# A change to a kernel

A Trainium2 kernel in Tile for eight cores. Each change is traced through the code before it is run; then its result is given, and at the end why.

## The inputs

From the reference program:

~~~python
kernel_name = 'mk_xattn_ffn_d1_seqx_r2_866993'
~~~

The reference program's inputs, by name, type and shape, before any split over the cores:

~~~text
x: bfloat16 [8, 512, 512]
ctx_1024: bfloat16 [8, 77, 512]
L0_xattn_Wq: bfloat16 [512, 512]
L0_xattn_bq: bfloat16 [512]
L0_xattn_Wk: bfloat16 [512, 512]
L0_xattn_bk: bfloat16 [512]
L0_xattn_Wv: bfloat16 [512, 512]
L0_xattn_bv: bfloat16 [512]
L0_ffn_W_qkv: bfloat16 [512, 1536]
L0_ffn_b_qkv: bfloat16 [1536]
L0_ffn_W_gate: bfloat16 [512, 8]
L0_ffn_b_gate: bfloat16 [8]
L0_ffn_W_experts: bfloat16 [8, 512, 512]
L0_ffn_b_experts: bfloat16 [8, 512]
~~~

## The kernel

This version passes the check below.

~~~python
import concourse.bass as bass
from concourse import mybir
from concourse.libnrt import (
    PhysicalAddress,
    get_dma_mask_from_physical,
    logical_to_physical_core_id,
)
from concourse.masks import make_identity
BF = mybir.dt.bfloat16
F32 = mybir.dt.float32
ACT = mybir.ActivationFunctionType
OP = mybir.AluOpType
AX = mybir.AxisListType
ENG = mybir.EngineType
GROUP = [list(range(8))]
CORES = ("core_a", "core_b", "hbm")
D, S, E, H, NE = 512, 512, 77, 16, 8
EPS = 1e-5
def input_shard_spec():
    return {"x": (CORES, None, None), "ctx_1024": (CORES, None, None)}
BOUND = 60.0
def fallback(tc, nc, psum, wk, att, q2T, k2T, vaug, blk, ident, scale):
    qm = wk.tile([128, 128], BF, name="fqm", bufs=1)
    mx = wk.tile([128, 1], F32, name="fmx", bufs=1)
    pr = wk.tile([128, S], BF, name="fpr", bufs=1)
    pT = wk.tile([128, 4, 128], BF, name="fpT", bufs=1)
    ri = wk.tile([128, 1], F32, name="fri", bufs=1)
    with tc.For_i(0, 4, 1) as qt, tc.For_i(0, 4, 1) as g:
        for j in range(4):
            sc = psum.tile([128, S], F32, name="fsc", tag="sc")
            tp = psum.tile([128, 4, 128], BF, name="ftp", tag="po0")
            po = psum.tile([128, 33], F32, name="fpo", tag="po1")
            nc.vector.tensor_scalar(qm[:], q2T[:, bass.ds(g, 1), bass.ds(qt * 128, 128)].squeeze(1), blk[:, j : j + 1], None, OP.mult)
            nc.tensor.matmul(sc[:], qm[:], k2T[:, bass.ds(g, 1), :].squeeze(1), start=True, stop=True)
            nc.vector.tensor_reduce(mx[:], sc[:], axis=AX.X, op=OP.max)
            nc.vector.tensor_scalar(mx[:], mx[:], -scale, None, OP.mult)
            nc.scalar.activation(pr[:], sc[:], ACT.Exp, bias=mx[:], scale=scale)
            for kt in range(4):
                nc.tensor.transpose(tp[:, kt, :], pr[:, kt * 128 : (kt + 1) * 128], ident[:])
            nc.vector.tensor_copy(pT[:], tp[:])
            for kt in range(4):
                nc.tensor.matmul(
                    po[:], pT[:, kt, :], vaug[:, kt, bass.ds(g * 4 + j, 1), :].squeeze(1), start=(kt == 0), stop=(kt == 3)
                )
            nc.vector.reciprocal(ri[:], po[:, 32:33])
            nc.vector.tensor_scalar(
                att[:, bass.ds(qt, 1), bass.ds(g * 128 + j * 32, 32)].squeeze(1), po[:, 0:32], ri[:], None, OP.mult
            )
def kernel(tc, ins, outs):
    nc = tc.nc
    out = outs[0]
    x_d = ins["x"][0]
    ext_d = ins["ctx_1024"][0]
    def wt(ap):
        return ap.rearrange("(t p) f -> p t f", p=128)
    with (
        tc.sbuf_pool(name="const", bufs=1) as cst,
        tc.sbuf_pool(name="wts", bufs=1) as wp,
        tc.sbuf_pool(name="act", bufs=1) as ap_,
        tc.sbuf_pool(name="work", bufs=2) as wk,
        tc.sbuf_pool(name="es", bufs=3) as esp,
    ):
        x = ap_.tile([128, 4, D], BF, name="x")
        xr = wt(x_d)
        for t in range(4):
            (nc.scalar if t == 1 else nc.sync).dma_start(out=x[:, t, :], in_=xr[:, t, :])
        wq = wp.tile([128, 4, D], BF, name="wq")
        wkk = wp.tile([128, 4, D], BF, name="wkk")
        ext = wp.tile([E, D], BF, name="ext")
        wv = wp.tile([128, 4, D], BF, name="wv")
        wqkv = wp.tile([128, 4, 3 * D], BF, name="wqkv")
        wg = wp.tile([128, 4, NE], BF, name="wg")
        we = wp.tile([128, NE, 4, D], BF, name="we")
        rows = wp.tile([12, 128], BF, name="rows")
        bvb = cst.tile([128, D], BF, name="bvb")
        bv2b = cst.tile([128, D], BF, name="bv2b")
        bgb = cst.tile([128, NE], BF, name="bgb")
        bex = cst.tile([NE, D], BF, name="bex")
        ident = cst.tile([128, 128], BF, name="ident")
        make_identity(nc, ident[:])
        nc.sync.dma_start(out=wq[:], in_=wt(ins["L0_xattn_Wq"][:, :]))
        nc.gpsimd.dma_start(out=rows[0:4, :], in_=ins["L0_xattn_bq"][:].rearrange("(a b) -> a b", b=128))
        nc.gpsimd.dma_start(out=rows[4:12, :], in_=ins["L0_ffn_b_qkv"][0 : 2 * D].rearrange("(a b) -> a b", b=128))
        nc.sync.dma_start(out=wkk[:], in_=wt(ins["L0_xattn_Wk"][:, :]))
        nc.sync.dma_start(out=ext[:], in_=ext_d)
        nc.sync.dma_start(out=wv[:], in_=wt(ins["L0_xattn_Wv"][:, :]))
        nc.sync.dma_start(out=bvb[:], in_=ins["L0_xattn_bv"][:].partition_broadcast(128))
        nc.sync.dma_start(out=wg[:], in_=wt(ins["L0_ffn_W_gate"][:, :]))
        nc.sync.dma_start(out=bgb[:], in_=ins["L0_ffn_b_gate"][:].partition_broadcast(128))
        wqkv_d = wt(ins["L0_ffn_W_qkv"][:, :])
        for j in (2, 1, 0):
            nc.sync.dma_start(out=wqkv[:, :, j * D : (j + 1) * D], in_=wqkv_d[:, :, j * D : (j + 1) * D])
        nc.sync.dma_start(out=bv2b[:], in_=ins["L0_ffn_b_qkv"][2 * D : 3 * D].partition_broadcast(128))
        nc.sync.dma_start(out=bex[:], in_=ins["L0_ffn_b_experts"][:, :])
        for e in range(NE):
            nc.sync.dma_start(out=we[:, e], in_=wt(ins["L0_ffn_W_experts"][e]))
        zt = cst.tile([128, S], BF, name="zt")
        nc.vector.memset(zt[:], 0.0)
        negh = cst.tile([128, 4], F32, name="negh")
        nc.vector.memset(negh[:], -0.5)
        iota8 = cst.tile([128, NE], F32, name="iota8")
        nc.gpsimd.iota(iota8[:], pattern=[[1, NE]], base=0, channel_multiplier=0, allow_small_or_imprecise_dtypes=True)
        blk = cst.tile([128, 4], F32, name="blk")
        nc.gpsimd.memset(blk[:], 1.0)
        nc.gpsimd.affine_select(
            out=blk[:], in_=blk[:], pattern=[[-32, 4]], base=0, channel_multiplier=1, compare_op=OP.is_ge, fill=0.0
        )
        nc.gpsimd.affine_select(
            out=blk[:], in_=blk[:], pattern=[[32, 4]], base=31, channel_multiplier=-1, compare_op=OP.is_ge, fill=0.0
        )
        ones = cst.tile([128, 1], F32, name="ones")
        nc.gpsimd.memset(ones[:], 1.0)
        vaug = ap_.tile([128, 4, H, 33], BF, name="vaug")
        nc.gpsimd.memset(vaug[:, :, :, 32:33], 1.0)
        dmy = cst.tile([128, 1], F32, name="dmy")
        xb = ap_.tile([128, 4, D], BF, name="xb", tag="xb")
        x1 = ap_.tile([128, 4, D], BF, name="x1")
        h = ap_.tile([128, 4, D], BF, name="h", tag="h")
        hT = ap_.tile([128, 4, S], BF, name="hT")
        h2 = ap_.tile([128, 4, D], BF, name="h2")
        h2T = ap_.tile([128, 4, S], BF, name="h2T")
        x1b = ap_.tile([128, 4, D], BF, name="x1b", tag="xb")
        att = ap_.tile([128, 4, D], BF, name="att", tag="vtok")
        q2T = ap_.tile([128, 4, S], BF, name="q2T", tag="qT")
        k2T = ap_.tile([128, 4, S], BF, name="k2T", tag="h")
        hs = ap_.tile([128, NE, 4, S], BF, name="hs")
        cb = ap_.tile([128, NE, S], BF, name="cb")
        cT = wk.tile([NE, 4, 128], BF, name="cT", bufs=1)
        flag = wk.tile([1, 1], mybir.dt.int32, name="flag", bufs=1)
        with tc.manual_schedule(engines={ENG.PE, ENG.Activation, ENG.DVE, ENG.Pool}):
            with tc.psum_pool(name="psA", bufs=1) as psA:
                def tpt():
                    return psA.tile([128, 4, 128], BF, name="tp", tag="tp", bufs=2)
                def mmt():
                    return psA.tile([128, S], F32, name="mm", tag="mm", bufs=4)
                nc.scalar.activation(dmy[:], negh[:, 0:1], ACT.Exp)
                wu = mmt()
                for i in range(9):
                    nc.tensor.matmul(wu[:], zt[:, :128], zt[:], start=True, stop=True)
                st = wk.tile([128, 4, 6], F32, name="st", bufs=1)
                mv = wk.tile([128, 4, 2], F32, name="mv", bufs=1)
                sd = wk.tile([128, 4], F32, name="sd", bufs=1)
                xm = wk.tile([128, 1], F32, name="xm", bufs=1)
                rs = wk.tile([128, 4], F32, name="rs", bufs=1)
                wkT = wp.tile([128, 4, D], BF, name="wkT")
                extT = wp.tile([128, 4, E], BF, name="extT")
                bT = cst.tile([128, 12], F32, name="bT")
                def bn(t):
                    nc.vector.bn_stats(st[:, t, :], x[:, t, :])
                def agg(t):
                    nc.vector.bn_aggr(mv[:, t, :], st[:, t, :])
                    nc.vector.tensor_scalar(sd[:, t : t + 1], mv[:, t, 1:2], EPS, None, OP.add)
                def rstd(q):
                    nc.gpsimd.tensor_tensor(rs[:, q], sd[:, q], negh[:, q], OP.pow)
                def norm(t):
                    nc.vector.tensor_scalar(
                        h[:, t, :], x[:, t, :], mv[:, t, 0:1], rs[:, t : t + 1], OP.subtract, OP.mult
                    )
                def warm(n):
                    for _ in range(n):
                        nc.tensor.matmul(wu[:], zt[:, :128], zt[:], start=True, stop=True)
                def transp(src, dstT, t, dve=False):
                    tp = tpt()
                    for c in range(4):
                        nc.tensor.transpose(tp[:, c, :], src[:, t, c * 128 : (c + 1) * 128], ident[:])
                    if dve:
                        nc.vector.tensor_copy(dstT[:, :, t * 128 : (t + 1) * 128], tp[:])
                    else:
                        nc.scalar.copy(dstT[:, :, t * 128 : (t + 1) * 128], tp[:])
                def wk_tr(hh):
                    tp = tpt()
                    for a in range(4):
                        nc.tensor.transpose(tp[:, a, :], wkk[:, a, hh * 128 : (hh + 1) * 128], ident[:])
                    nc.scalar.copy(wkT[:, hh, :], tp[:].rearrange("p a b -> p (a b)"))
                bn(0)
                bn(1)
                jk = wk.tile([128, D], BF, name="jk")
                nc.scalar.activation(jk[:], x[:, 3, :], ACT.Copy, accum_out=xm[:])
                agg(0)
                rstd(slice(0, 1))
                bn(2)
                agg(1)
                rstd(slice(1, 2))
                norm(0)
                transp(h, hT, 0)
                nc.vector.tensor_scalar(mv[:, 3, 0:1], xm[:], 1.0 / D, None, OP.mult)
                nc.vector.tensor_scalar(xm[:], xm[:], -1.0 / D, None, OP.mult)
                jk = wk.tile([128, D], BF, name="jk")
                nc.scalar.activation(jk[:], x[:, 3, :], ACT.Square, bias=xm[:], accum_out=mv[:, 3, 1:2])
                agg(2)
                rstd(slice(2, 3))
                norm(1)
                warm(1)
                transp(h, hT, 1)
                nc.vector.tensor_scalar(sd[:, 3:4], mv[:, 3, 1:2], 1.0 / D, EPS, OP.mult, OP.add)
                rstd(slice(3, 4))
                norm(2)
                norm(3)
                warm(1)
                transp(h, hT, 2)
                tpb = psA.tile([128, 12], BF, name="tpb", tag="tp", bufs=2)
                nc.tensor.transpose(tpb[:], rows[:], ident[:12, :12])
                transp(h, hT, 3, dve=True)
                nc.vector.tensor_copy(bT[:], tpb[:])
                kx = wk.tile([128, 4, E], BF, name="kx", bufs=1)
                qT = ap_.tile([128, 4, S], BF, name="qT", tag="qT")
                for c in range(4):
                    pq = mmt()
                    for a in range(4):
                        nc.tensor.matmul(
                            pq[:], wq[:, a, c * 128 : (c + 1) * 128], hT[:, a, :], start=(a == 0), stop=(a == 3)
                        )
                    nc.vector.tensor_scalar(qT[:, c, :], pq[:], bT[:, c : c + 1], None, OP.add)
                    wk_tr(c)
                    if c == 2:
                        tp = tpt()
                        for a in range(4):
                            nc.tensor.transpose(tp[:, a, :E], ext[:, a * 128 : (a + 1) * 128], ident[:E, :E])
                        nc.scalar.copy(extT[:], tp[:, :, :E])
                pk = psA.tile([128, 4, E], F32, name="pk", tag="mm", bufs=4)
                for hh in range(4):
                    for a in range(4):
                        nc.tensor.matmul(
                            pk[:, hh, :], wkk[:, a, hh * 128 : (hh + 1) * 128], extT[:, a, :],
                            start=(a == 0), stop=(a == 3),
                        )
                nc.scalar.copy(kx[:], pk[:])
                vext = wk.tile([E, D], BF, name="vext", bufs=1)
                vtok = ap_.tile([128, 4, D], BF, name="vtok", tag="vtok")
                sself = wk.tile([128, 4], F32, name="sself", bufs=1)
                mx = wk.tile([128, 4], F32, name="mx", bufs=1)
                nm = wk.tile([128, 4], F32, name="nm", bufs=1)
                e0 = wk.tile([128, 4], F32, name="e0", bufs=1)
                ee = wk.tile([128, 4, E], BF, name="ee", bufs=1)
                ssum = wk.tile([128, 4], F32, name="ssum", bufs=1)
                rr = wk.tile([128, 4], F32, name="rr", bufs=1)
                dg = wk.tile([128, 4, 128], BF, name="dg", bufs=1)
                eT = wk.tile([E, 4, 128], BF, name="eT", bufs=1)
                ps_s = [None, None]
                def scores(i):
                    ps_s[i] = psA.tile([128, 2, E], F32, name="ps_s", tag="ss", bufs=2)
                    pps = []
                    for t in (2 * i, 2 * i + 1):
                        pp = mmt()
                        pps.append(pp)
                        for hh in range(4):
                            lw = qT[:, hh, t * 128 : (t + 1) * 128]
                            nc.tensor.matmul(ps_s[i][:, t % 2, :], lw, kx[:, hh, :], start=(hh == 0), stop=(hh == 3))
                            nc.tensor.matmul(pp[:], lw, wkT[:, hh, :], start=(hh == 0), stop=(hh == 3))
                    return pps
                def self_score(t, pp):
                    jk = wk.tile([128, D], BF, name="jk")
                    nc.vector.tensor_tensor_reduce(
                        out=jk[:], in0=pp[:], in1=h[:, t, :], op0=OP.mult, op1=OP.add, scale=1.0, scalar=0.0,
                        accum_out=sself[:, t : t + 1],
                    )
                def softmax(i):
                    q = slice(2 * i, 2 * i + 2)
                    nc.vector.tensor_reduce(mx[:, q], ps_s[i][:], axis=AX.X, op=OP.max)
                    nc.vector.tensor_tensor(mx[:, q], mx[:, q], sself[:, q], OP.max)
                    nc.vector.tensor_tensor(e0[:, q], sself[:, q], mx[:, q], OP.subtract)
                    nc.vector.tensor_scalar(nm[:, q], mx[:, q], -1.0, None, OP.mult)
                    nc.scalar.activation(e0[:, q], e0[:, q], ACT.Exp)
                    for t in (2 * i, 2 * i + 1):
                        nc.scalar.activation(
                            ee[:, t, :], ps_s[i][:, t % 2, :], ACT.Exp, bias=nm[:, t : t + 1],
                            accum_out=ssum[:, t : t + 1],
                        )
                    for t in (2 * i, 2 * i + 1):
                        nc.vector.tensor_scalar(dg[:, t, :], ident[:], e0[:, t : t + 1], None, OP.mult)
                    nc.vector.tensor_tensor(ssum[:, q], ssum[:, q], e0[:, q], OP.add)
                    nc.vector.reciprocal(rr[:, q], ssum[:, q])
                def e_tr(i):
                    tp = tpt()
                    for t in (2 * i, 2 * i + 1):
                        nc.tensor.transpose(tp[:E, t % 2, :], ee[:, t, :], ident[:])
                    nc.vector.tensor_copy(eT[:, 2 * i : 2 * i + 2, :], tp[:E, 0:2, :])
                def v_tok(t):
                    pv = mmt()
                    for a in range(4):
                        nc.tensor.matmul(
                            pv[:], hT[:, a, t * 128 : (t + 1) * 128], wv[:, a, :], start=(a == 0), stop=(a == 3)
                        )
                    nc.scalar.copy(vtok[:, t, :], pv[:])
                xs = wk.tile([128, 4], F32, name="xs", bufs=1)
                sq = wk.tile([128, 4], F32, name="sq", bufs=1)
                lg = wk.tile([128, 4, NE], F32, name="lg", bufs=1)
                for t in range(4):
                    nc.gpsimd.tensor_tensor(xb[:, t, :], x[:, t, :], bvb[:], OP.add)
                def x1_mm(t):
                    px = mmt()
                    nc.tensor.matmul(px[:], dg[:, t, :], vtok[:, t, :], start=True, stop=False)
                    nc.tensor.matmul(px[:], eT[:, t, :], vext[:], start=False, stop=True)
                    return px
                def x1_ev(t, px):
                    nc.vector.scalar_tensor_tensor(
                        x1[:, t, :], px[:], rr[:, t : t + 1], xb[:, t, :], OP.mult, OP.add,
                        accum_out=xs[:, t : t + 1],
                    )
                def x1_stat(t):
                    nc.vector.tensor_scalar(xs[:, t : t + 1], xs[:, t : t + 1], -1.0 / D, None, OP.mult)
                    jk = wk.tile([128, D], BF, name="jk")
                    nc.scalar.activation(
                        jk[:], x1[:, t, :], ACT.Square, bias=xs[:, t : t + 1], accum_out=sq[:, t : t + 1]
                    )
                def x1_var(t):
                    nc.vector.tensor_scalar(sd[:, t : t + 1], sq[:, t : t + 1], 1.0 / D, EPS, OP.mult, OP.add)
                def x1_norm(t):
                    nc.vector.tensor_scalar(
                        h2[:, t, :], x1[:, t, :], xs[:, t : t + 1], rs[:, t : t + 1], OP.add, OP.mult
                    )
                def x1_bn(t):
                    nc.vector.bn_stats(st[:, t, :], x1[:, t, :])
                def x1_bn_norm(t):
                    nc.vector.tensor_scalar(
                        h2[:, t, :], x1[:, t, :], mv[:, t, 0:1], rs[:, t : t + 1], OP.subtract, OP.mult
                    )
                def gate_mm(i):
                    pg = psA.tile([128, 2, NE], F32, name="pg", tag="ss", bufs=2)
                    for t in (2 * i, 2 * i + 1):
                        for a in range(4):
                            nc.tensor.matmul(
                                pg[:, t % 2, :], h2T[:, a, t * 128 : (t + 1) * 128], wg[:, a, :],
                                start=(a == 0), stop=(a == 3),
                            )
                    return pg
                def gate_ev(i, pg):
                    nc.vector.tensor_tensor(
                        lg[:, 2 * i : 2 * i + 2, :], pg[:], bgb[:].unsqueeze(1).to_broadcast([128, 2, NE]), OP.add
                    )
                def v_ops(pool, t, eng):
                    cell = {}
                    def mm(a):
                        if a == 0:
                            cell["pv"] = pool.tile(
                                [128, D], F32, name="pv2", tag="mm" if pool is psA else "pm", bufs=4 if pool is psA else 2
                            )
                        nc.tensor.matmul(
                            cell["pv"][:], h2T[:, a, t * 128 : (t + 1) * 128], wqkv[:, a, 2 * D :],
                            start=(a == 0), stop=(a == 3),
                        )
                        if a == 3:
                            src = cell["pv"][:].rearrange("p (h d) -> p h d", d=32)
                            if eng is nc.scalar:
                                eng.copy(vaug[:, t, :, 0:32], src)
                            else:
                                eng.tensor_copy(vaug[:, t, :, 0:32], src)
                    return [(lambda a=a: mm(a)) for a in range(4)]
                mq = wk.tile([128, 2, 4], F32, name="mq", bufs=1)
                def qk_ops(pool, c, j, lo=0, hi=S):
                    cell = {}
                    def mm(a):
                        if a == 0:
                            cell["pq"] = pool.tile(
                                [128, S], F32, name="pq2", tag="mm" if pool is psA else "pm", bufs=4 if pool is psA else 2
                            )
                        pq = cell["pq"]
                        nc.tensor.matmul(
                            pq[:, lo:hi], wqkv[:, a, j * D + c * 128 : j * D + (c + 1) * 128], h2T[:, a, lo:hi],
                            start=(a == 0), stop=(a == 3),
                        )
                        if a == 3 and pool is not psA:
                            qk_ev(c, j, pq, lo, hi)
                    return cell, [(lambda a=a: mm(a)) for a in range(4)]
                def qk_ev(c, j, pq, lo, hi):
                    nc.vector.tensor_scalar(
                        (q2T, k2T)[j][:, c, lo:hi], pq[:, lo:hi], bT[:, 4 + 4 * j + c : 5 + 4 * j + c], None, OP.add
                    )
                def qk_abs(c, j):
                    nc.vector.tensor_reduce(
                        mq[:, j, c : c + 1], (q2T, k2T)[j][:, c, :], axis=AX.X, op=OP.max, apply_absolute_value=True
                    )
                pp = scores(0)
                self_score(0, pp[0])
                self_score(1, pp[1])
                softmax(0)
                v_tok(0)
                v_tok(1)
                e_tr(0)
                pe_ = mmt()
                for a in range(4):
                    nc.tensor.matmul(pe_[:E, :], extT[:, a, :], wv[:, a, :], start=(a == 0), stop=(a == 3))
                nc.scalar.copy(vext[:], pe_[:E, :])
                px = [x1_mm(0), x1_mm(1)]
                x1_ev(0, px[0])
                x1_stat(0)
                x1_ev(1, px[1])
                x1_bn(1)
                x1_var(0)
                agg(1)
                rstd(slice(0, 2))
                pp = scores(1)
                self_score(2, pp[0])
                x1_norm(0)
                x1_bn_norm(1)
                self_score(3, pp[1])
                softmax(1)
                v_tok(2)
                v_tok(3)
                transp(h2, h2T, 0)
                e_tr(1)
                px = [x1_mm(2), x1_mm(3)]
                x1_ev(2, px[0])
                x1_stat(2)
                x1_ev(3, px[1])
                x1_bn(3)
                x1_var(2)
                agg(3)
                rstd(slice(2, 4))
                transp(h2, h2T, 1)
                pg0 = gate_mm(0)
                for t in range(2):
                    for f in v_ops(psA, t, nc.scalar):
                        f()
                x1_norm(2)
                x1_bn_norm(3)
                halves = []
                for j in (1, 0):
                    cell, fs = qk_ops(psA, 0, j, 0, 256)
                    for f in fs:
                        f()
                    halves.append((j, cell))
                transp(h2, h2T, 2)
                transp(h2, h2T, 3, dve=True)
                for j, cell in halves:
                    qk_ev(0, j, cell["pq"], 0, 256)
                pg1 = gate_mm(1)
                for j in (0, 1):
                    cell, fs = qk_ops(psA, 0, j, 256, 512)
                    for f in fs:
                        f()
                    qk_ev(0, j, cell["pq"], 256, 512)
                gate_ev(0, pg0)
                gate_ev(1, pg1)
                for t in range(4):
                    nc.gpsimd.tensor_tensor(x1b[:, t, :], x1[:, t, :], bv2b[:], OP.add)
            m8 = wk.tile([128, 4, NE], F32, name="m8", bufs=1)
            i8 = wk.tile([128, 4, NE], mybir.dt.uint32, name="i8", bufs=1)
            i8f = wk.tile([128, 4, 2], F32, name="i8f", bufs=1)
            ge = wk.tile([128, 4, NE], F32, name="ge", bufs=1)
            gs = wk.tile([128, 4], F32, name="gs", bufs=1)
            k0 = wk.tile([128, 4, NE], F32, name="k0", bufs=1)
            k1 = wk.tile([128, 4, NE], F32, name="k1", bufs=1)
            comb = wk.tile([128, 4, NE], BF, name="comb", bufs=1)
            for t in range(4):
                nc.vector.max(m8[:, t, :], lg[:, t, :])
            nc.vector.tensor_tensor(ge[:], lg[:], m8[:, :, 0:1].to_broadcast([128, 4, NE]), OP.subtract)
            for t in range(4):
                nc.vector.max_index(i8[:, t, :], m8[:, t, :], lg[:, t, :])
            nc.vector.tensor_copy(i8f[:], i8[:, :, 0:2])
            iob = iota8[:].unsqueeze(1).to_broadcast([128, 4, NE])
            nc.vector.tensor_tensor(k0[:], iob, i8f[:, :, 0:1].to_broadcast([128, 4, NE]), OP.is_equal)
            nc.vector.tensor_tensor(k1[:], iob, i8f[:, :, 1:2].to_broadcast([128, 4, NE]), OP.is_equal)
            nc.vector.tensor_tensor(k0[:], k0[:], k1[:], OP.add)
            def gate_exp():
                nc.scalar.activation(ge[:], ge[:], ACT.Exp)
            def gate_rest(pool):
                nc.vector.tensor_reduce(gs[:], ge[:], axis=AX.X, op=OP.add)
                nc.vector.reciprocal(gs[:], gs[:])
                nc.vector.tensor_tensor(k0[:], k0[:], ge[:], OP.mult)
                nc.vector.tensor_tensor(comb[:], k0[:], gs[:].unsqueeze(2).to_broadcast([128, 4, NE]), OP.mult)
                tp = pool.tile([128, 4, 128], BF, name="ctp", tag="pm", bufs=2)
                for t in range(4):
                    nc.tensor.transpose(tp[:NE, t, :], comb[:, t, :], ident[:])
                nc.vector.tensor_copy(cT[:], tp[:NE])
                cdram = nc.dram_tensor("cdram", [NE, S], BF)
                nc.sync.dma_start(out=cdram[:, :], in_=cT[:].rearrange("e t s -> e (t s)"))
                nc.sync.dma_start(
                    out=cb[:],
                    in_=cdram[:, :].rearrange("e s -> (e s)").partition_broadcast(128).rearrange("p (e s) -> p e s", e=NE),
                )
            def hs_ev(e):
                nc.vector.tensor_tensor(hs[:, e], h2T[:], cb[:, e, :].unsqueeze(1).to_broadcast([128, 4, S]), OP.mult)
            recv = [ap_.tile([128, 8, D], BF, name=f"recv{t}") for t in range(4)]
            stage = [ap_.tile([128, D], BF, name=f"stage{t}") for t in range(4)]
            scale = 1.0 / (32.0**0.5)
            with tc.psum_pool(name="psB", bufs=1, reuse_waits="tile") as psB:
                state = {"pm": {}}
                def moe_pm(t):
                    if t not in state["pm"]:
                        state["pm"][t] = psB.tile([128, D], F32, name="pm", tag="pm", bufs=2)
                    return state["pm"][t]
                def moe_ops(t, lo=0, hi=D):
                    def bias():
                        nc.tensor.matmul(moe_pm(t)[:, lo:hi], cT[:, t, :], bex[:, lo:hi], start=True, stop=False)
                    def mm(e, a):
                        nc.tensor.matmul(
                            moe_pm(t)[:, lo:hi], hs[:, e, a, t * 128 : (t + 1) * 128], we[:, e, a, lo:hi],
                            start=False, stop=(e == NE - 1 and a == 3),
                        )
                    return [bias] + [(lambda e=e, a=a: mm(e, a)) for e in range(NE) for a in range(4)]
                fill = v_ops(psB, 2, nc.vector) + v_ops(psB, 3, nc.vector)
                for c in range(1, 4):
                    for j in (1, 0):
                        fill += qk_ops(psB, c, j)[1]
                fill += moe_ops(0) + [lambda: guard()] + moe_ops(1)
                done = [0]
                def filler(n):
                    for f in fill[done[0] : done[0] + n]:
                        f()
                    done[0] = min(len(fill), done[0] + n)
                def guard():
                    mp = wk.tile([128, 4], F32, name="mp", bufs=1)
                    mp4 = wk.tile([128, 4, 4], F32, name="mp4", bufs=1)
                    nc.vector.tensor_tensor(mp[:], mq[:, 0, :], mq[:, 1, :], OP.mult)
                    nc.vector.tensor_tensor(
                        mp4[:], mp[:].unsqueeze(2).to_broadcast([128, 4, 4]),
                        blk[:].unsqueeze(1).to_broadcast([128, 4, 4]), OP.mult,
                    )
                    pb = psB.tile([1, 16], F32, name="pb", tag="pm", bufs=2)
                    nc.tensor.matmul(pb[:], ones[:], mp4[:].rearrange("p a b -> p (a b)"), start=True, stop=True)
                    fl = wk.tile([1, 1], F32, name="fl", bufs=1)
                    nc.vector.tensor_reduce(fl[:], pb[:], axis=AX.X, op=OP.max)
                    nc.vector.tensor_scalar(flag[:], fl[:], BOUND / scale, None, OP.is_le)
                po = None
                units = [(g, kt) for g in range(4) for kt in range(4)]
                pend = None
                HS = {4: (0,), 5: (1,), 6: (2, 3), 7: (4,), 8: (5,), 9: (6, 7)}
                ABS = {2: 0, 4: 1, 6: 2, 8: 3}
                FILL = [4, 4, 5, 5] + [6] * 12
                def av(g, kt, es, po, j0, j1):
                    for j in range(j0, j1):
                        for qt in range(4):
                            nc.tensor.matmul(
                                po[qt // 2][:, qt % 2, j, :], es[:, j, qt * 128 : (qt + 1) * 128],
                                vaug[:, kt, 4 * g + j, :],
                                start=(kt == 0 and j == 0 and qt % 2 == 0), stop=(kt == 3), skip_group_check=True,
                            )
                def po_ev(g, po):
                    for i in range(2):
                        ri = wk.tile([128, 2, 4], F32, name="ri")
                        nc.vector.reciprocal(ri[:], po[i][:, :, :, 32])
                        nc.vector.tensor_tensor(
                            att[:, 2 * i : 2 * i + 2, g * 128 : (g + 1) * 128].rearrange("p u (j d) -> p u j d", d=32),
                            po[i][:, :, :, 0:32], ri[:].unsqueeze(3).to_broadcast([128, 2, 4, 32]), OP.mult,
                        )
                for r, (g, kt) in enumerate(units):
                    sc = psB.tile([128, 4, S], F32, name="sc", tag="sc")
                    es = esp.tile([128, 4, S], BF, name="es")
                    for j in range(4):
                        nc.tensor.matmul(
                            sc[:, j, :], k2T[32 * j : 32 * j + 32, g, kt * 128 : (kt + 1) * 128],
                            q2T[32 * j : 32 * j + 32, g, :], start=True, stop=True,
                        )
                    for u in range(2):
                        nc.scalar.activation(
                            es[:, 2 * u : 2 * u + 2, :], sc[:, 2 * u : 2 * u + 2, :], ACT.Exp, scale=scale
                        )
                    if r == 0:
                        gate_exp()
                    if pend:
                        av(*pend, 2, 4)
                        if pend[1] == 3:
                            po_ev(pend[0], pend[3])
                    if kt == 0:
                        po = [psB.tile([128, 2, 4, 33], F32, name=f"po{i}", tag=f"po{i}") for i in range(2)]
                    for e in HS.get(r, ()):
                        hs_ev(e)
                    filler(FILL[r])
                    if r == 1:
                        gate_rest(psB)
                    if r in ABS:
                        qk_abs(ABS[r], 0)
                        qk_abs(ABS[r], 1)
                    if r == 15:
                        safe = nc.values_load(
                            flag[:], min_val=0, max_val=1,
                            skip_runtime_bounds_check_because="the flag is the result of a comparison",
                        )
                    av(g, kt, es, po, 0, 2)
                    pend = (g, kt, es, po)
                av(*pend, 2, 4)
                po_ev(pend[0], pend[3])
                with tc.collective(replica_groups=GROUP, shared_outs=[r[:] for r in recv], sems=5) as cc:
                    def send(i, t, lo, hi):
                        nc.vector.tensor_tensor(stage[t][:, lo:hi], moe_pm(t)[:, lo:hi], x1b[:, t, lo:hi], OP.add)
                        rows_t = out[:, t * 128 : (t + 1) * 128, lo:hi].rearrange("r p d -> p r d")
                        for arm in tc.SwitchCoreId([ENG.Pool, ENG.SP], n=256):
                            me = arm.logical % 8
                            dst = logical_to_physical_core_id(arm.logical - me, arm.node_id_4, trn_type="TRN2")
                            if me:
                                pa = PhysicalAddress.from_phys(dst, node_id=arm.node_id_4)
                                cc.remote_dma(
                                    recv[t][:, me, lo:hi], stage[t][:, lo:hi], remote_sem=cc.sems[i], pid=pa.pnc,
                                    routing_id=pa.rid, dma_engine_mask=get_dma_mask_from_physical(arm.pa.phys, dst),
                                )
                            else:
                                cc.wait_entry_barrier(synchronizes=[recv[t][:, :, lo:hi]])
                                n = sum(
                                    get_dma_mask_from_physical(
                                        logical_to_physical_core_id(arm.logical + r, arm.node_id_4, trn_type="TRN2"), dst
                                    ).bit_count()
                                    for r in range(1, 8)
                                )
                                nc.sync.dma_start(out=rows_t[:, 0, :], in_=stage[t][:, lo:hi])
                                cc.wait_inc(cc.sems[i], n, acquire=[recv[t][:, :, lo:hi]])
                                nc.sync.dma_start(out=rows_t[:, 1:, :], in_=recv[t][:, 1:, lo:hi])
                    with tc.If(safe < 1):
                        fallback(tc, nc, psB, wk, att, q2T, k2T, vaug, blk, ident, scale)
                    for t in range(4):
                        nc.gpsimd.tensor_tensor(x1b[:, t, :], att[:, t, :], x1b[:, t, :], OP.add)
                    filler(len(fill))
                    for t in range(4):
                        if t < 2:
                            send(t, t, 0, D)
                        elif t == 2:
                            for f in moe_ops(2):
                                f()
                            send(2, 2, 0, D)
                        else:
                            for k, (lo, hi) in enumerate(((0, D // 2), (D // 2, D))):
                                state["pm"].pop(3, None)
                                for f in moe_ops(3, lo, hi):
                                    f()
                                send(3 + k, 3, lo, hi)
~~~

## The check

Each version is built for the chip and then run in the instruction-level simulator with its race detector on. The run must end, and the outputs must be finite and agree with the reference within bounds. A version can fail by a data race, a semaphore race, a deadlock, NaN or inf, wrong values, a read of memory that it has not written, or a refusal by the build. The simulator fills memory that was never written with NaN and refuses most reads of bytes that still belong to an earlier tile. Tile gives a tile its slot at its first write; tiles of one tag take their slots in the order in which the code first writes them, while other ready work may be reordered; a deadlock over slots is found when the kernel is built.

## Change 1, to the kernel above

~~~diff
--- before.py
+++ after.py
@@ -173,32 +173,32 @@
                         nc.tensor.transpose(tp[:, a, :], wkk[:, a, hh * 128 : (hh + 1) * 128], ident[:])
                     nc.scalar.copy(wkT[:, hh, :], tp[:].rearrange("p a b -> p (a b)"))
                 bn(0)
-                bn(1)
                 jk = wk.tile([128, D], BF, name="jk")
-                nc.scalar.activation(jk[:], x[:, 3, :], ACT.Copy, accum_out=xm[:])
+                nc.scalar.activation(jk[:], x[:, 1, :], ACT.Copy, accum_out=xm[:])
+                nc.scalar.activation(mv[:, 1, 0:1], xm[:], ACT.Copy, scale=1.0 / D)
+                nc.scalar.activation(xm[:], xm[:], ACT.Copy, scale=-1.0 / D)
+                jk = wk.tile([128, D], BF, name="jk")
+                nc.scalar.activation(jk[:], x[:, 1, :], ACT.Square, bias=xm[:], accum_out=mv[:, 1, 1:2])
+                nc.scalar.activation(sd[:, 1:2], mv[:, 1, 1:2], ACT.Copy, scale=1.0 / D, bias=EPS)
+                bn(2)
                 agg(0)
                 rstd(slice(0, 1))
-                bn(2)
-                agg(1)
-                rstd(slice(1, 2))
+                bn(3)
+                agg(2)
+                rstd(slice(2, 3))
                 norm(0)
                 transp(h, hT, 0)
-                nc.vector.tensor_scalar(mv[:, 3, 0:1], xm[:], 1.0 / D, None, OP.mult)
-                nc.vector.tensor_scalar(xm[:], xm[:], -1.0 / D, None, OP.mult)
-                jk = wk.tile([128, D], BF, name="jk")
-                nc.scalar.activation(jk[:], x[:, 3, :], ACT.Square, bias=xm[:], accum_out=mv[:, 3, 1:2])
-                agg(2)
-                rstd(slice(2, 3))
-                norm(1)
-                warm(1)
-                transp(h, hT, 1)
-                nc.vector.tensor_scalar(sd[:, 3:4], mv[:, 3, 1:2], 1.0 / D, EPS, OP.mult, OP.add)
+                rstd(slice(1, 2))
+                agg(3)
                 rstd(slice(3, 4))
                 norm(2)
+                warm(1)
+                transp(h, hT, 2)
+                norm(1)
+                transp(h, hT, 1)
                 norm(3)
                 warm(1)
-                transp(h, hT, 2)
-                tpb = psA.tile([128, 12], BF, name="tpb", tag="tp", bufs=2)
+                tpb = psA.tile([128, 12], BF, name="tpb", tag="ss", bufs=2)
                 nc.tensor.transpose(tpb[:], rows[:], ident[:12, :12])
                 transp(h, hT, 3, dve=True)
                 nc.vector.tensor_copy(bT[:], tpb[:])
@@ -370,6 +370,10 @@
                     nc.vector.tensor_reduce(
                         mq[:, j, c : c + 1], (q2T, k2T)[j][:, c, :], axis=AX.X, op=OP.max, apply_absolute_value=True
                     )
+                pe_ = mmt()
+                for a in range(4):
+                    nc.tensor.matmul(pe_[:E, :], extT[:, a, :], wv[:, a, :], start=(a == 0), stop=(a == 3))
+                nc.scalar.copy(vext[:], pe_[:E, :])
                 pp = scores(0)
                 self_score(0, pp[0])
                 self_score(1, pp[1])
@@ -377,10 +381,6 @@
                 v_tok(0)
                 v_tok(1)
                 e_tr(0)
-                pe_ = mmt()
-                for a in range(4):
-                    nc.tensor.matmul(pe_[:E, :], extT[:, a, :], wv[:, a, :], start=(a == 0), stop=(a == 3))
-                nc.scalar.copy(vext[:], pe_[:E, :])
                 px = [x1_mm(0), x1_mm(1)]
                 x1_ev(0, px[0])
                 x1_stat(0)
@@ -391,13 +391,18 @@
                 rstd(slice(0, 2))
                 pp = scores(1)
                 self_score(2, pp[0])
+                v_tok(2)
+                self_score(3, pp[1])
                 x1_norm(0)
                 x1_bn_norm(1)
-                self_score(3, pp[1])
+                transp(h2, h2T, 0)
+                transp(h2, h2T, 1)
+                v_tok(3)
                 softmax(1)
-                v_tok(2)
-                v_tok(3)
-                transp(h2, h2T, 0)
+                pg0 = gate_mm(0)
+                vf = v_ops(psA, 0, nc.scalar)
+                for f in vf:
+                    f()
                 e_tr(1)
                 px = [x1_mm(2), x1_mm(3)]
                 x1_ev(2, px[0])
@@ -407,29 +412,29 @@
                 x1_var(2)
                 agg(3)
                 rstd(slice(2, 4))
-                transp(h2, h2T, 1)
-                pg0 = gate_mm(0)
-                for t in range(2):
-                    for f in v_ops(psA, t, nc.scalar):
-                        f()
+                for f in v_ops(psA, 1, nc.scalar):
+                    f()
                 x1_norm(2)
                 x1_bn_norm(3)
                 halves = []
-                for j in (1, 0):
-                    cell, fs = qk_ops(psA, 0, j, 0, 256)
-                    for f in fs:
-                        f()
-                    halves.append((j, cell))
+                for c in range(2):
+                    for j in (1, 0):
+                        cell, fs = qk_ops(psA, c, j, 0, 256)
+                        for f in fs:
+                            f()
+                        halves.append((c, j, cell))
                 transp(h2, h2T, 2)
                 transp(h2, h2T, 3, dve=True)
-                for j, cell in halves:
-                    qk_ev(0, j, cell["pq"], 0, 256)
+                for c, j, cell in halves[:2]:
+                    qk_ev(c, j, cell["pq"], 0, 256)
                 pg1 = gate_mm(1)
                 for j in (0, 1):
                     cell, fs = qk_ops(psA, 0, j, 256, 512)
                     for f in fs:
                         f()
                     qk_ev(0, j, cell["pq"], 256, 512)
+                for c, j, cell in halves[2:]:
+                    qk_ev(c, j, cell["pq"], 0, 256)
                 gate_ev(0, pg0)
                 gate_ev(1, pg1)
                 for t in range(4):
@@ -492,8 +497,9 @@
                 fill = v_ops(psB, 2, nc.vector) + v_ops(psB, 3, nc.vector)
                 for c in range(1, 4):
                     for j in (1, 0):
-                        fill += qk_ops(psB, c, j)[1]
-                fill += moe_ops(0) + [lambda: guard()] + moe_ops(1)
+                        fill += qk_ops(psB, c, j, 256 if c == 1 else 0, S)[1]
+                m0 = moe_ops(0)
+                fill += m0 + [lambda: guard()] + moe_ops(1)
                 done = [0]
                 def filler(n):
                     for f in fill[done[0] : done[0] + n]:
@@ -516,8 +522,8 @@
                 units = [(g, kt) for g in range(4) for kt in range(4)]
                 pend = None
                 HS = {4: (0,), 5: (1,), 6: (2, 3), 7: (4,), 8: (5,), 9: (6, 7)}
-                ABS = {2: 0, 4: 1, 6: 2, 8: 3}
-                FILL = [4, 4, 5, 5] + [6] * 12
+                ABS = {8: 0, 9: 1, 10: 2, 11: 3}
+                FILL = [5, 5, 6, 6] + [5] * 7 + [6] * 5
                 def av(g, kt, es, po, j0, j1):
                     for j in range(j0, j1):
                         for qt in range(4):
~~~

### Trace

1. Hunks, in order.
 - Statistics: `x[:, 1, :]` moves to five ACT instructions through `xm`, `mv[:, 1]` and `sd[:, 1:2]`. Tile 3 moves to `bn(3)`/`agg(3)`, the transposes run 0, 2, 1, 3, and `tpb` moves from tag `tp` to `ss`.
 - `pe_`/`vext` moves ahead of `scores(0)` (tag `mm`).
 - Second half: `v_tok(2)`, `v_tok(3)`, both h2 transposes, `gate_mm(0)` and `v_ops(psA, 0)` move around `softmax(1)`.
 - `halves` grows to four `mm` tiles, with c = 0 and 1.
 - `fill`: c = 1 covers columns 256:512 only. `m0` is a name only.
 - `ABS` and `FILL` change.

2. Statistics, values. `activation(jk, x[:, 1, :], ACT.Copy, accum_out=xm[:])` gives the row sum. The next Copy with `scale=1.0 / D` writes the mean to `mv[:, 1, 0:1]`, and then `xm` becomes minus the mean. The Square with `bias=xm[:]` accumulates the squared deviations into `mv[:, 1, 1:2]`. The last Copy writes `sum/D + EPS` to `sd[:, 1:2]`, which `rstd(slice(1, 2))` raises to −0.5. `norm(1)` reads `mv[:, 1, 0:1]` and `rs[:, 1:2]`. These equal what `agg(1)` would have left, and nobody reads `mv[:, 1, 1:2]` as a variance before the x1 `agg(1)` rewrites it.

3. Are the new ACT operands legal? Inputs and outputs of the three small Copies are fp32 [128,1] in SBUF, at 4-byte offsets. Scale is an immediate, and `bias=EPS` is an immediate on Copy. The Trainium skill's ScalarE page gives `func(scale * in + bias)` with immediates allowed for both. A builder restriction on Copy with a constant bias is not printed; this stays a small open risk.

4. Do consecutive ACT instructions read `xm` stale? The Trainium skill's VectorE page warns that a ScalarE accumulator output used by the very next instruction is stale without a semaphore. Here `xm`, `mv` and `sd` are pool tiles with tracked read-after-write dependences, and `manual_schedule` fixes order without any printed line that turns off tracking. The in-place Copy on `xm` follows the mean Copy that reads it. The chain is ordered.

5. Tile 3: `bn(3)` writes `st[:, 3]`, `agg(3)` writes `mv[:, 3]` and `sd[:, 3:4]`, and `rstd(slice(3, 4))` precedes `norm(3)`. Tile 2: `bn(2)`, `agg(2)`, `rstd`, `norm(2)`. `st[:, 1]` is first written by `x1_bn(1)`, ahead of its only `agg(1)`. No unwritten column is read.

6. Can this order lock? Pool's `rstd(1)` waits for the ACT chain, which stands before ACT's `transp(h, hT, 0)` copy and needs only `x`. DVE order is norm 0, agg 3, norm 2, norm 1, norm 3, and PE transposes in the same order. The `tp` tag has two slots: t0, t2, t1, t3. t1 takes t0's slot after an ACT copy, and t3 takes t2's. `jk` has two slots, both used on ACT and then by `self_score`, each released by its writer. No circle.

7. Tag `ss`, two slots: tpb, ps_s0, ps_s1, pg0, pg1. tpb is read by `tensor_copy(bT...)`, which sits on DVE before any `qT` evacuation, so ps_s1 gets its slot. pg0 needs ps_s0, last read by the exps of `softmax(0)`. pg1 needs ps_s1, last read by the exps of `softmax(1)`; `gate_mm(1)` is far later on PE. pg0 stays until `gate_ev(0)` at the end, and nothing else asks for `ss`. The widest tile is 616 bytes, within a bank. Banks: 2 + 4 + 2 = 8, as before.

8. Early `pe_`: it reads `extT`, written at c == 2, and `wv`. Its `mm` predecessors are pq1, pq2, pq3, pk, so it needs pq0 freed by the c = 0 DVE add. `vext` is written on ACT before `x1_mm(0)`. The removed block leaves no second writer.

9. Tag `mm` in the second half: px0, px1, pp2, pp3, pv2, pv3, v0, px2, px3, v1. pv2 needs px0, read by `x1_ev(0)`, earlier on DVE. pv3 needs px1. v0 needs pp2 (`self_score(2)`). px2 needs pp3 (`self_score(3)`). px3 needs pv2, an ACT copy before the h2 transposes.

10. Does the moved work circle through three engines? PE: scores(1), v_tok(2), h2 transposes 0 and 1, v_tok(3), gate_mm(0), v_ops 0, e_tr(1). DVE: self_score 2 and 3, x1_norm(0), x1_bn_norm(1), then softmax(1). ACT: pv2 copy, two h2T copies, pv3 copy, exps, v0 copy. The h2 transposes need x1_norm(0) and x1_bn_norm(1), which stand before softmax(1) on DVE and need pp2, pp3 and Pool's earlier `rstd(slice(0, 2))` done first. The exps need DVE's `nm`, which needs no later ACT work. e_tr(1) needs the exps, which come after pv3 on ACT; pv3 precedes e_tr on PE. All arrows point backward.

11. `gate_mm(0)` and `v_ops` 0 read `h2T` columns 0:256, both now written before them. `vaug[:, 0, :, 0:32]` is disjoint from the memset column.

12. Four `halves`: c0j1, c0j0, c1j1, c1j0 hold all four `mm` slots. Does the next `qk_ops(psA, 0, j, 256, 512)` wait for ever? `for c, j, cell in halves[:2]` evacuates two on DVE before those matmuls are needed, and the last PE work that DVE ahead of it waits on is the dve `transp` 3, earlier on PE and in tag `tp`. Two slots are free for the two tiles. `halves[2:]` is evacuated afterwards, before psB. Each cell is its own dict and one bank, so `start=True` of one group clears no other's bits.

13. Coverage for c = 1: columns 0:256 from `halves[2:]` with bT index `4 + 4*j + 1`, and 256:512 from fill, both j. `k2T` takes `h`'s slot after `self_score(3)`, and `q2T` takes `qT`'s after scores(1). Both precede on the engines concerned.

14. Fill: 8 v items, 24 qk items (8–31), m0 at 32–64, guard at 65, moe 1 at 66–98. Running totals: r0 5, r1 10, r2 16, r3 22, r4 27, r5 32, r6 37, r7 42, r8 47, r9 52, r10 57, r11 63, r12 69, r15 87. The list has 4 + 7 + 5 = 16 entries.
 - v2 and v3 are done by r1, and are read at r2 and r3.
 - c = 1 is done in r2, read at r4. c = 2 (to 23) is done in r4, read at r8. c = 3 is done in r5, read at r11 by `qk_abs` and at r12 by the score matmuls.
 - e = 0 matmuls (33–36) run in r6, and hs0 was written in r4. e = 4 (49–52) begins in r9, after r7. e = 6 and 7 (57–64) run in r11 and r12, after r9.
 - `ABS` ends at r11; guard runs in r12, so `mq` is whole. `values_load` comes at r15.

15. Tag `pm`, two slots: after r1, item 9 leaves c1j1 open with a = 0 and 1 done when `gate_rest` asks for `ctp`. v3 was evacuated by its DVE copy at item 7, so `ctp` gets that slot, in another bank than the open group. `cT`'s copy frees it before item 12; item 11's `qk_ev` comes after it on DVE and blocks nothing on PE earlier. At guard, moe 0 holds one slot and pb the other; `tensor_reduce(fl...)` frees pb for moe 1. `filler(len(fill))` finishes items 87–98 before the sends.

16. Weighing: no fault found. The riskiest new access is the ACT chain through `xm` with the immediate bias on Copy, closed by the tile dependences and by the affine form of the activation. Next is the fourfold hold on `mm`, closed by `halves[:2]` being evacuated before the later tiles. The forecast is a pass.

Verdict before the run: it passes the check (chance of passing: 86 in 100).

### Result

The version passed the check.

## Why change 1 passed

A near version deadlocked:

~~~text
concourse.bass_interp.DeadlockException: Deadlock detected!
Tile pb_1119 (needed by I-1120, InstMatmult from kernel.py::517) is waiting for a slot of tag 'pm' of pool 'psB' (bufs=2); all of that tag's slots are held by pm_1054, pm_850.
If the tiles on a line above must be live at the same time, raise bufs= for their tag or give some of them another tag.
Core 0, ins I-1122, InstTensorReduce from kernel.py::519 deadlocked waiting for instruction I-1120, InstMatmult from kernel.py::517 to complete in instruction I-1122
Core 0, ins I-1123, InstTensorScalarPtr from kernel.py::520 deadlocked waiting for instruction I-1122, InstTensorReduce from kernel.py::519 to complete in instruction I-1123
[cut]
~~~

From that version to this one:

~~~diff
--- before.py
+++ after.py
@@ -499,6 +499,6 @@
                     for j in (1, 0):
                         fill += qk_ops(psB, c, j, 256 if c == 1 else 0, S)[1]
-                m1 = moe_ops(1)
-                fill += moe_ops(0) + m1[:10] + [lambda: guard()] + m1[10:]
+                m0 = moe_ops(0)
+                fill += m0 + [lambda: guard()] + moe_ops(1)
                 done = [0]
                 def filler(n):
@@ -523,5 +523,5 @@
                 pend = None
                 HS = {4: (0,), 5: (1,), 6: (2, 3), 7: (4,), 8: (5,), 9: (6, 7)}
-                ABS = {9: 0, 10: 1, 11: 2, 12: 3}
+                ABS = {8: 0, 9: 1, 10: 2, 11: 3}
                 FILL = [5, 5, 6, 6] + [5] * 7 + [6] * 5
                 def av(g, kt, es, po, j0, j1):
~~~

The tightest place is tag `pm` of `psB` with `bufs=2`, at the moment `guard()` writes `pb`. The message gives the first half of the rule: a tile waits until a slot of its tag is free. The second half is that Tile releases a tile's slot only after all of that tile's accesses.

In the passing version `fill` is `m0 + [lambda: guard()] + moe_ops(1)`. When guard runs at r12, only moe 0's accumulator holds a slot. It stays held until `send(0, ...)` reads it after the loop. The other slot was last used by the c = 3 projections, whose `qk_ev` copy was issued in r5. `pb` takes it, `tensor_reduce(fl[:], pb[:], ...)` frees it, and only then does moe 1 write its first matmul.

The near version placed `m1[:10]` ahead of guard. Its first item, `bias()`, already claims the second slot for moe 1. Both accumulators then wait for sends that follow guard in the order that `manual_schedule` fixes, so `pb` can never get a slot. The message bears this out: `pb_1119` waits for tag `pm`, held by `pm_1054, pm_850`. Only `moe_pm` gives a tile the name `pm`, so the holders are the accumulators of moe 1 and moe 0.

`ABS` must also end before guard: the last `qk_abs` is at r11, and guard is item 65, run in r12.

On a chip. No chip run of this version is shown, and a pass in the simulator leaves that open.

The trace in hindsight. The forecast was right. Step 15 decided it: at guard one `pm` slot is moe 0's, the other is free for `pb`, and moe 1 comes after. Recounted, item 65 falls in r12 (items 63 to 68), and `ABS` ends at r11.

Step 8 names the wrong tile. With four `mm` slots, `pq3` follows `wu`, `pk` takes the slot that `pq0` frees, and `pe_` needs the one that `pq1` frees, by the c = 1 DVE add. That add also stands earlier in the code, so the forecast does not change.

The doubt in step 3, whether ACT Copy accepts `bias=EPS`, is settled for build and simulator by the pass. Step 4 leaned on Tile's dependence tracking inside `manual_schedule`, whose code is not printed.

To carry over. When a list of deferred PE work is reordered, count the tiles of one PSUM tag whose last reader comes after the list, and check that a short-lived tile of that tag is placed before they fill every slot.
